# A change to a kernel

A Trainium2 kernel in Tile. Each change is traced through the code before it is run; then its result is given, and at the end why.

## The inputs

From the reference program:

~~~python
kernel_name = 'mk_conv_attn_hybrid_d2_conv_nchw256_2a61af'
~~~

The reference program's inputs, by name, type and shape:

~~~text
x: float32 [8, 256, 32, 32]
L0_conv_norm1_w: float32 [256]
L0_conv_norm1_b: float32 [256]
L0_conv_norm2_w: float32 [256]
L0_conv_norm2_b: float32 [256]
L0_conv_gamma1: float32 [256, 1, 1]
L0_conv_gamma2: float32 [256, 1, 1]
L0_conv_qkv_w: float32 [512, 256]
L0_conv_qkv_g: float32 [512]
L0_conv_qkv_b: float32 [512]
L0_conv_qkv_m: float32 [512]
L0_conv_qkv_v: float32 [512]
L0_conv_pe_w: float32 [256, 1, 3, 3]
L0_conv_pe_g: float32 [256]
L0_conv_pe_b: float32 [256]
L0_conv_pe_m: float32 [256]
L0_conv_pe_v: float32 [256]
L0_conv_proj_w: float32 [256, 256]
L0_conv_proj_g: float32 [256]
L0_conv_proj_b: float32 [256]
L0_conv_proj_m: float32 [256]
L0_conv_proj_v: float32 [256]
L0_conv_pi_w: float32 [1024, 256]
L0_conv_dw_w: float32 [1024, 1, 3, 3]
L0_conv_fft_p: float32 [256, 1, 1, 8, 5]
L0_conv_po_w: float32 [256, 512]
L1_attn_WQ: float32 [256, 256]
L1_attn_WK: float32 [256, 256]
L1_attn_WV: float32 [256, 256]
L1_ffn_Wr: float32 [256, 8]
L1_ffn_br: float32 [8]
L1_ffn_W1: float32 [8, 256, 256]
L1_ffn_b1: float32 [8, 256]
L1_ffn_g1: float32 [8, 256]
L1_ffn_be1: float32 [8, 256]
L1_ffn_m1: float32 [8, 256]
L1_ffn_v1: float32 [8, 256]
L1_ffn_W2: float32 [8, 256, 256]
L1_ffn_b2: float32 [8, 256]
L1_ffn_g2: float32 [8, 256]
L1_ffn_be2: float32 [8, 256]
L1_ffn_m2: float32 [8, 256]
L1_ffn_v2: float32 [8, 256]
L1_ffn_Wo: float32 [8, 256, 256]
L1_ffn_bo: float32 [8, 256]
~~~

## The kernel

This version passes the check below. Parts that the changes do not touch are left out, as marked.

~~~python
import math
from contextlib import ExitStack
import concourse.bass as bass
import concourse.tile as tile
from concourse import mybir
from concourse.masks import make_identity
from concourse._compat import with_exitstack
F32 = mybir.dt.float32
F32R = mybir.dt.float32r
BF16 = mybir.dt.bfloat16
AF = mybir.ActivationFunctionType
ALU = mybir.AluOpType
AX = mybir.AxisListType
PSUM = bass.MemoryType.PSUM
DRAM = bass.MemoryType.DRAM
P = 128
B, C, H, W = 8, 256, 32, 32
N = H * W
HALF = 512
KC = C // P
NH, KD, HD = 4, 32, 64
HID = 2 * C
NE = 8
PS = 8
NT = N // P
QC = 256
BAND = PS * W
BN_EPS = 1e-5
RMS_EPS = 1e-6
LN_EPS = 1e-5
A_EPS = 1e-9
MOE_EPS = 1e-3
_VEC = [
    ("n1w", 2), ("n1b", 2), ("n2w", 2), ("n2b", 2), ("gam1", 2), ("gam2", 2),
    ("qkv_g", 4), ("qkv_b", 4), ("qkv_m", 4), ("qkv_v", 4),
    ("pe_g", 2), ("pe_b", 2), ("pe_m", 2), ("pe_v", 2),
    ("proj_g", 2), ("proj_b", 2), ("proj_m", 2), ("proj_v", 2),
    ("pe_w", 18), ("dw_w", 72),
    ("b1", 16), ("g1", 16), ("be1", 16), ("m1", 16), ("v1", 16),
    ("b2", 16), ("g2", 16), ("be2", 16), ("m2", 16), ("v2", 16),
    ("bo", 16),
]
_VOFF = {}
_n = 0
for _name, _w in _VEC:
# ... lines 46 to 51 stand in the diff
    tc: tile.TileContext,
    x: bass.AP,
    vecs: bass.AP,
    qkv_wT: bass.AP,
    proj_wT: bass.AP,
    pi_wT: bass.AP,
    po_wT: bass.AP,
    fft_pT: bass.AP,
    wqT: bass.AP,
    wkT: bass.AP,
    wvT: bass.AP,
    wr: bass.AP,
    br: bass.AP,
    w1: bass.AP,
    w2: bass.AP,
    wo: bass.AP,
    c_dft: bass.AP,
    c_idft: bass.AP,
    c_sel: bass.AP,
    out: bass.AP,
):
    nc = tc.nc
    xv = x.rearrange("b (k p) h w -> b p k (h w)", p=P)
    ov = out.rearrange("b (k p) h w -> b p k (h w)", p=P)
    const = ctx.enter_context(tc.tile_pool(name="const", bufs=1))
    dram = ctx.enter_context(tc.tile_pool(name="dram", bufs=1, space=DRAM))
    small = ctx.enter_context(tc.tile_pool(name="small", bufs=4))
    vec = const.tile([P, NVEC], F32, name="vec")
    nc.sync.dma_start(vec, vecs)
    def col(name, i=0, n=1):
        o, w = _VOFF[name]
        assert i + n <= w
        return vec[:, o + i : o + i + n]
    def cols(name):
        return col(name, 0, _VOFF[name][1])
    ident = const.tile([P, P], F32, name="ident")
    make_identity(nc, ident)
    mean_c = const.tile([P, P], F32, name="mean_c")
    nc.gpsimd.memset(mean_c, 1.0 / C)
    def const_col(val, name):
        c = const.tile([P, 1], F32, tag=name, name=name)
        nc.gpsimd.memset(c, val)
        return c
    eps_bn = const_col(BN_EPS, "eps_bn")
    eps_rms = const_col(RMS_EPS, "eps_rms")
    eps_ln = const_col(LN_EPS, "eps_ln")
    eps_moe = const_col(MOE_EPS, "eps_moe")
    def bn_fold(g, b, m, v, eps, name, extra=None):
        n = _VOFF[g][1]
        s = const.tile([P, n], F32, tag=f"{name}_s", name=f"{name}_s")
        o = const.tile([P, n], F32, tag=f"{name}_o", name=f"{name}_o")
        nc.scalar.activation(s, cols(v), AF.Sqrt, bias=eps)
        nc.vector.reciprocal(s, s)
        nc.vector.tensor_mul(s, s, cols(g))
        if extra is None:
            nc.vector.tensor_mul(o, cols(m), s)
            nc.vector.tensor_sub(o, cols(b), o)
        else:
            nc.vector.tensor_sub(o, cols(extra), cols(m))
            nc.vector.tensor_mul(o, o, s)
            nc.vector.tensor_add(o, o, cols(b))
        return s, o
    def transpose_rows(p, width, pT, q0, ps_t):
        nj = width // P
        for j0 in range(0, nj, 4):
            jn = min(4, nj - j0)
            tp = ps_t.tile([P, 4, P], F32, tag="tp", name="tp")
# ... lines 119 to 124 stand in the diff
        wpool = l0.enter_context(tc.tile_pool(name="w0", bufs=1))
        one = l0.enter_context(tc.tile_pool(name="one0", bufs=1))
        two = l0.enter_context(tc.tile_pool(name="two0", bufs=2))
        ps_s = l0.enter_context(tc.tile_pool(name="ps_s0", bufs=2, space=PSUM))
        ps_o = l0.enter_context(tc.tile_pool(name="ps_o0", bufs=1, space=PSUM))
        ps_m = l0.enter_context(tc.tile_pool(name="ps_m0", bufs=2, space=PSUM))
        def load_x(b):
            t[b] = two.tile([P, KC, N], F32, tag="t", name="t", bufs=3)
            nc.sync.dma_start(t[b], xv[b])
        load_x(0)
        qkvw = wpool.tile([P, KC, 2 * C], F32, name="qkvw")
        nc.sync.dma_start(qkvw, qkv_wT.rearrange("(k p) o -> p k o", p=P))
        projw = wpool.tile([P, KC, C], F32, name="projw")
        nc.sync.dma_start(projw, proj_wT.rearrange("(k p) o -> p k o", p=P))
        piw = wpool.tile([P, KC, 2 * HID], F32, name="piw")
        nc.sync.dma_start(piw, pi_wT.rearrange("(k p) o -> p k o", p=P))
        pow_ = wpool.tile([P, HID // P, C], F32, name="pow_")
        nc.sync.dma_start(pow_, po_wT.rearrange("(k p) o -> p k o", p=P))
        dft = wpool.tile([P, P], F32, name="dft")
        nc.sync.dma_start(dft, c_dft)
        idft = wpool.tile([P, P], F32, name="idft")
        nc.sync.dma_start(idft, c_idft)
        load_x(1)
        nf = PS * (PS // 2 + 1)
        filt = wpool.tile([P, 2, C], F32, name="filt")
        with tc.tile_pool(name="fset", bufs=1) as fset:
            sel = fset.tile([nf, P], F32, name="sel")
            nc.sync.dma_start(sel, c_sel)
            fp = fset.tile([nf, C], F32, name="fp")
            nc.sync.dma_start(fp, fft_pT)
            fps = ps_m.tile([P, HALF], F32, tag="mm", name="fps")
# ... lines 156 to 168 stand in the diff
        nc.gpsimd.memset(pick, 0.0)
        nc.gpsimd.affine_select(
            out=pick, in_=pick, compare_op=ALU.not_equal, fill=1.0, base=0,
            pattern=[[-1, NH], [0, P]], channel_multiplier=1,
        )
        nc.gpsimd.tensor_copy(pick_m, pick)
        pickr = one.tile([P, NH, HD], F32, tag="full", name="pickr")
        nc.gpsimd.memset(pickr, 0.0)
        for half in range(2):
            nc.gpsimd.affine_select(
                out=pickr, in_=pickr, compare_op=ALU.not_equal, fill=1.0, base=-(4 + 4 * half),
# ... lines 180 to 190 stand in the diff
            return p
        vpad = [padded(f"vpad{i}") for i in range(KC)]
        hpad = [padded(f"hpad{i}") for i in range(2)]
# ... lines 194 to 404 stand in the diff
        nc.sync.dma_start(t[b], t_d[b])
    zpool = ctx.enter_context(tc.tile_pool(name="z", bufs=1))
    wm = ctx.enter_context(tc.tile_pool(name="wm", bufs=1))
    z = [zpool.tile([P, KC, N], F32, tag=f"z{b}", name=f"z{b}") for b in range(B)]
    wrs = wm.tile([P, KC, NE], F32, name="wrs")
    nc.sync.dma_start(wrs, wr.rearrange("(k p) e -> p k e", p=P))
    brs = wm.tile([1, NE], F32, name="brs")
    nc.sync.dma_start(brs, br)
    ones1 = wm.tile([1, P], F32, name="ones1")
    nc.gpsimd.memset(ones1, 1.0)
    wT = wm.tile([NE, N], F32, name="wT")
    def layer_norm(b, work, ps_m):
        for h in range(2):
            hs = slice(h * HALF, (h + 1) * HALF)
            mu = ps_m.tile([P, HALF], F32, tag="mm", name="mu")
            for k in range(KC):
                nc.tensor.matmul(mu, mean_c, t[b][:, k, hs], start=(k == 0), stop=(k == KC - 1))
            sq = work.tile([P, KC, HALF], F32, tag="sq", name="sq")
            for k in range(KC):
                nc.vector.tensor_sub(z[b][:, k, hs], t[b][:, k, hs], mu)
                nc.gpsimd.tensor_mul(sq[:, k, :], z[b][:, k, hs], z[b][:, k, hs])
            var = ps_m.tile([P, HALF], F32, tag="mm", name="var")
            for k in range(KC):
                nc.tensor.matmul(var, mean_c, sq[:, k, :], start=(k == 0), stop=(k == KC - 1))
            r = work.tile([P, HALF], F32, tag="r", name="r")
            nc.scalar.activation(r, var, AF.Sqrt, bias=eps_ln)
            nc.vector.reciprocal(r, r)
            for k in range(KC):
                nc.vector.tensor_mul(z[b][:, k, hs], z[b][:, k, hs], r)
    with ExitStack() as l1:
        wpool = l1.enter_context(tc.tile_pool(name="w1", bufs=1))
        one = l1.enter_context(tc.tile_pool(name="one1", bufs=1))
        two = l1.enter_context(tc.tile_pool(name="two1", bufs=2))
        ps_s = l1.enter_context(tc.tile_pool(name="ps_s1", bufs=2, space=PSUM))
        ps_t = l1.enter_context(tc.tile_pool(name="ps_t1", bufs=2, space=PSUM))
        ps_m = l1.enter_context(tc.tile_pool(name="ps_m1", bufs=2, space=PSUM))
        ws = []
        for nm_, src in (("wq", wqT), ("wk", wkT), ("wv", wvT)):
            w_ = wpool.tile([P, KC, C], F32, tag=nm_, name=nm_)
            nc.sync.dma_start(w_, src.rearrange("(k p) o -> p k o", p=P))
            ws.append(w_)
        wq_s, wk_s, wv_s = ws
        feat = wpool.tile([P, KC, N], F32, name="feat")
        def causal_attention(b):
            layer_norm(b, one, ps_m)
            q = one.tile([P, KC, N], F32, tag="q", name="q")
            kk = one.tile([P, KC, N], F32, tag="k", name="kk")
            for g in range(KC):
                for h in range(2):
                    hs = slice(h * HALF, (h + 1) * HALF)
                    for w_, dst, sc in ((wq_s, q, 1.0 / math.sqrt(C)), (wk_s, kk, 1.0)):
                        pq = ps_m.tile([P, HALF], F32, tag="mm", name="pq1")
                        for k in range(KC):
                            nc.tensor.matmul(
                                pq, w_[:, k, g * P : (g + 1) * P], z[b][:, k, hs], start=(k == 0), stop=(k == KC - 1)
                            )
                        nc.scalar.activation(dst[:, g, hs], pq, AF.Copy, scale=sc)
            v = one.tile([P, NT, C], F32, tag="v", name="v")
            for j in range(0, NT, 2):
                pv = ps_m.tile([P, 2, C], F32, tag="mm", name="pv")
                for i in range(2):
                    js = slice((j + i) * P, (j + i + 1) * P)
                    for k in range(KC):
                        nc.tensor.matmul(pv[:, i, :], z[b][:, k, js], wv_s[:, k, :], start=(k == 0), stop=(k == KC - 1))
                nc.vector.tensor_copy(v[:, j : j + 2, :], pv)
            for qc in range(N // QC):
                nq = QC // P
                pT = one.tile([P, NT, QC], F32, tag="pT", name="pT1")
                for qt in range(nq):
                    i = qc * nq + qt
                    q0 = i * P
                    width = q0 + P
                    s = ps_s.tile([P, N], F32, tag="s", name="s1")
                    for h in range(2):
                        hs = slice(h * HALF, (h + 1) * HALF)
                        for k in range(KC):
                            nc.tensor.matmul(
                                s[:, hs], q[:, k, q0 : q0 + P], kk[:, k, hs], start=(k == 0), stop=(k == KC - 1)
                            )
                    nm = small.tile([P, 1], F32, tag="nm", name="nm1")
                    nc.vector.tensor_reduce(nm, s, AX.X, ALU.max, negate=True)
                    pr = two.tile([P, N], F32, tag="pr", name="pr1")
                    nc.scalar.activation(pr[:, :width], s[:, :width], AF.Exp, bias=nm)
# ... lines 488 to 496 left out
                    sm = small.tile([P, 1], F32, tag="sm", name="sm1")
                    nc.vector.scalar_tensor_tensor(
                        pr[:, :width], s[:, :width], 0.0, pr[:, :width], ALU.not_equal, ALU.mult, accum_out=sm
                    )
                    rs = small.tile([P, 1], F32, tag="rs", name="rs1")
                    nc.vector.tensor_scalar_add(rs, sm, A_EPS)
                    nc.vector.reciprocal(rs, rs)
                    nc.gpsimd.tensor_scalar(pr[:, :width], pr[:, :width], rs, 1.0, ALU.mult, ALU.mult)
                    transpose_rows(pr, width, pT, qt * P, ps_t)
                po = ps_m.tile([P, KC, QC], F32, tag="mm", name="po1")
                nj = (qc + 1) * nq
                for g in range(KC):
                    for j in range(nj):
                        c0 = max(0, j * P - qc * QC)
                        nc.tensor.matmul(
                            po[:, g, c0:], v[:, j, g * P : (g + 1) * P], pT[:, j, c0:], start=(j == 0), stop=(j == nj - 1)
                        )
                tb = t[b][:, :, qc * QC : (qc + 1) * QC]
                nc.vector.tensor_add(tb, tb, po)
        for b in range(B):
            causal_attention(b)
            layer_norm(b, one, ps_m)
# ... lines 519 to 522 left out
        nc.vector.tensor_scalar_mul(feat, feat, 1.0 / B)
        pwT = ps_s.tile([NE, N], F32, tag="s", name="pwT")
        for i in range(NT):
            lg = ps_m.tile([P, NE], F32, tag="mm", name="lg")
# ... lines 527 to 529 left out
            nm = small.tile([P, 1], F32, tag="nm", name="nmg")
            nc.vector.tensor_reduce(nm, lg, AX.X, ALU.max, negate=True)
            ge = small.tile([P, NE], F32, tag="ge", name="ge")
            sm = small.tile([P, 1], F32, tag="sm", name="smg")
            nc.scalar.activation(ge, lg, AF.Exp, bias=nm, accum_out=sm)
            rs = small.tile([P, 1], F32, tag="rs", name="rsg")
            nc.vector.reciprocal(rs, sm)
            nc.vector.tensor_scalar_mul(ge, ge, rs)
            nc.tensor.transpose(pwT[:, i * P : (i + 1) * P], ge, ident)
        nc.vector.tensor_copy(wT, pwT)
    with ExitStack() as l2:
        wp = l2.enter_context(tc.tile_pool(name="we", bufs=2))
        hp = l2.enter_context(tc.tile_pool(name="hp", bufs=2))
        ps = l2.enter_context(tc.tile_pool(name="ps2", bufs=8, space=PSUM))
        s1, o1 = bn_fold("g1", "be1", "m1", "v1", eps_moe, "bn1", extra="b1")
        s2, o2 = bn_fold("g2", "be2", "m2", "v2", eps_moe, "bn2", extra="b2")
        sel8 = hp.tile([NE, NE, P], F32, name="sel8", bufs=1)
# ... lines 547 to 556 left out
        for e in range(NE):
            w1s = wp.tile([P, KC, C], F32, tag="w1s", name="w1s")
            nc.sync.dma_start(w1s, w1[e].rearrange("(k p) o -> p k o", p=P))
            w2s = wp.tile([P, KC, C], F32, tag="w2s", name="w2s")
            nc.sync.dma_start(w2s, w2[e].rearrange("(k p) o -> p k o", p=P))
            wos = wp.tile([P, KC, C], F32, tag="wos", name="wos")
            nc.sync.dma_start(wos, wo[e].rearrange("(k p) o -> p k o", p=P))
            wb = wp.tile([P, N], F32, tag="wb", name="wb")
            for h in range(2):
                hs = slice(h * HALF, (h + 1) * HALF)
                pw = ps.tile([P, HALF], F32, tag="mm", name="pw")
                nc.tensor.matmul(pw, sel8[:, e, :], wT[:, hs], start=True, stop=True)
                nc.scalar.copy(wb[:, hs], pw)
            for b in range(B):
                for h in range(2):
                    hs = slice(h * HALF, (h + 1) * HALF)
                    def layer(dst, w_, src, sc, bi):
                        for g in range(KC):
                            pm = ps.tile([P, HALF], F32, tag="mm", name="pm")
                            for k in range(KC):
                                nc.tensor.matmul(
                                    pm, w_[:, k, g * P : (g + 1) * P], src[:, k, :], start=(k == 0), stop=(k == KC - 1)
                                )
                            c = KC * e + g
                            nc.scalar.activation(
                                dst[:, g, :], pm, AF.Relu, bias=bi[:, c : c + 1], scale=sc[:, c : c + 1]
                            )
                    h1 = hp.tile([P, KC, HALF], F32, tag="h1", name="h1")
                    layer(h1, w1s, z[b][:, :, hs], s1, o1)
                    h2 = hp.tile([P, KC, HALF], F32, tag="h2", name="h2")
                    layer(h2, w2s, h1, s2, o2)
                    for g in range(KC):
                        py = ps.tile([P, HALF], F32, tag="mm", name="pye")
                        for k in range(KC):
                            nc.tensor.matmul(
                                py, wos[:, k, g * P : (g + 1) * P], h2[:, k, :], start=(k == 0), stop=(k == KC - 1)
                            )
                        y = hp.tile([P, HALF], F32, tag="y", name="y", bufs=3)
                        nc.vector.scalar_tensor_tensor(
                            y, py, col("bo", KC * e + g), wb[:, hs], ALU.add, ALU.mult
                        )
                        nc.gpsimd.tensor_add(t[b][:, g, hs], t[b][:, g, hs], y)
# ... lines 599 to 604 left out
def _dft_constants(np):
    ps, nv = PS, PS // 2 + 1
    yy, xx = np.meshgrid(np.arange(ps), np.arange(ps), indexing="ij")
    basis, sel = [], []
    for v in range(nv):
        for u in range(ps):
            edge = v in (0, ps // 2)
            if edge and u > ps // 2:
                continue
            alone = edge and u in (0, ps // 2)
            row = np.zeros((ps, nv))
            row[u, v] += 0.5 if edge else 1.0
            if edge:
                row[(-u) % ps, v] += 0.5
            phase = 2.0 * np.pi * (u * yy + v * xx) / ps
            norm = np.sqrt((1.0 if alone else 2.0) / (ps * ps))
            basis.append(norm * np.cos(phase))
            sel.append(row)
            if not alone:
                basis.append(norm * np.sin(phase))
                sel.append(row)
    n = ps * ps
    basis, sel = np.stack(basis), np.stack(sel).reshape(n, ps * nv)
    dft = np.zeros((ps, 2, ps, 2, n))
    for k in range(2):
        dft[:, k, :, k, :] = basis.transpose(1, 2, 0)
    dft = dft.reshape(2 * n, 2 * n)
    sel = np.concatenate([sel, sel]).T
    return [np.ascontiguousarray(a, dtype=np.float32) for a in (dft, dft.T, sel)]
def kernel(**inputs):
# ... lines 635 to 637 left out
    from concourse import mybir as _mybir
    from concourse.bass_utils import run_bass_kernel_spmd as _run
    i = {k: _np.asarray(v) for k, v in inputs.items()}
    l0, l1 = "L0_conv_", "L1_ffn_"
    perm = _np.arange(C + 2 * NH * KD).reshape(NH, 2 * KD + HD)
    perm = _np.concatenate(
        [perm[:, :KD].reshape(-1), perm[:, KD : 2 * KD].reshape(-1), perm[:, 2 * KD :].reshape(-1)]
# ... lines 645 to 649 left out
    v = {
        "n1w": groups(i[l0 + "norm1_w"]), "n1b": groups(i[l0 + "norm1_b"]),
        "n2w": groups(i[l0 + "norm2_w"]), "n2b": groups(i[l0 + "norm2_b"]),
        "gam1": groups(i[l0 + "gamma1"]), "gam2": groups(i[l0 + "gamma2"]),
        "pe_w": taps(i[l0 + "pe_w"]), "dw_w": taps(i[l0 + "dw_w"]), "bo": groups(i[l1 + "bo"]),
# ... lines 655 to 662 left out
    dft, idft, sel = _dft_constants(_np)
    given = {
        "x": i["x"],
        "vecs": _np.concatenate([v[name] for name, _ in _VEC], axis=1),
# ... lines 667 to 670 left out
        "fft_pT": i[l0 + "fft_p"].reshape(C, -1).T,
# ... lines 672 to 679 left out
        "c_dft": dft,
        "c_idft": idft,
# ... lines 682 to 684 left out
    arrays, args = {}, []
    for name in _ARRAYS:
        a = _np.ascontiguousarray(given[name])
        arrays[f"in_{name}_dram"] = a
        args.append(nc.dram_tensor(f"in_{name}_dram", a.shape, _mybir.dt.from_np(a.dtype), kind="ExternalInput").ap())
    args.append(nc.dram_tensor("out_0_dram", (B, C, H, W), F32, kind="ExternalOutput").ap())
    with _tile.TileContext(nc) as tc:
        conv_attn_hybrid_kernel(tc, *args)
    r = _run(nc, [arrays], core_ids=[0])
    return r.results[0]["out_0_dram"]
~~~

## The check

Each version is built for the chip and then run in the instruction-level simulator with its race detector on. The run must end, and the outputs must be finite and agree with the reference within bounds. A version can fail by a data race, a semaphore race, a deadlock, NaN or inf, wrong values, a read of memory that it has not written, or a refusal by the build. The simulator fills memory that was never written with NaN and refuses most reads of bytes that still belong to an earlier tile. Tile gives a tile its slot at its first write; tiles of one tag take their slots in the order in which the code first writes them, while other ready work may be reordered; a deadlock over slots is found when the kernel is built.

## Change 1, to the kernel above

~~~diff
--- before.py
+++ after.py
@@ -46,6 +46,14 @@
     _VOFF[_name] = (_n, _w)
     _n += _w
 NVEC = _n
+class InOrder:
+    def __init__(self, tc, engine):
+        self._tc, self._engine = tc, engine
+    def __getattr__(self, name):
+        method = getattr(self._engine, name)
+        def call(*args, **kwargs):
+            return self._tc.keep_in_program_order(method(*args, **kwargs))
+        return call
 @with_exitstack
 def conv_attn_hybrid_kernel(
     ctx: ExitStack,
@@ -119,6 +127,7 @@
             for j in range(jn):
                 nc.tensor.transpose(tp[:, j, :], p[:, (j0 + j) * P : (j0 + j + 1) * P], ident)
             nc.scalar.copy(pT[:, j0 : j0 + jn, q0 : q0 + P], tp[:, :jn, :])
+    pe, act, dve, pool = (InOrder(tc, e) for e in (nc.tensor, nc.scalar, nc.vector, nc.gpsimd))
     t_d = [dram.tile([P, KC, N], F32, tag=f"td{b}", name=f"td{b}") for b in range(B)]
     t = [None] * B
     with ExitStack() as l0:
@@ -156,13 +165,34 @@
             nc.tensor.matmul(fps[:, :C], sel, fp, start=True, stop=True)
             nc.vector.tensor_copy(filt[:, 0, :], fps[:, :C])
             nc.vector.tensor_copy(filt[:, 1, :], fps[:, :C])
+        def through(w, bname, n, name):
+            ps = ps_m.tile([P, HALF], F32, tag="mm", name="thr")
+            for g in range(n):
+                for k in range(KC):
+                    nc.tensor.matmul(
+                        ps[:, g : g + 1], w[:, k, g * P : (g + 1) * P], col(bname, k), start=(k == 0), stop=(k == KC - 1)
+                    )
+            r = const.tile([P, n], F32, tag=name, name=name)
+            nc.vector.tensor_copy(r, ps[:, :n])
+            return r
         qkv_s, qkv_o = bn_fold("qkv_g", "qkv_b", "qkv_m", "qkv_v", eps_bn, "qkv")
+        qkv_n = through(qkvw, "n1b", 4, "qkv_n")
+        nc.vector.tensor_mul(qkv_n, qkv_n, qkv_s)
+        nc.vector.tensor_add(qkv_o, qkv_o, qkv_n)
         nc.vector.tensor_scalar_mul(qkv_s[:, 0:1], qkv_s[:, 0:1], KD ** -0.5)
         nc.vector.tensor_scalar_mul(qkv_o[:, 0:1], qkv_o[:, 0:1], KD ** -0.5)
         pe_s, pe_o = bn_fold("pe_g", "pe_b", "pe_m", "pe_v", eps_bn, "pe")
+        pe_w = const.tile([P, KC, 9], F32, name="pe_w")
+        for g in range(KC):
+            nc.vector.tensor_scalar_mul(pe_w[:, g, :], col("pe_w", 9 * g, 9), pe_s[:, g : g + 1])
         proj_s, proj_o = bn_fold("proj_g", "proj_b", "proj_m", "proj_v", eps_bn, "proj")
         nc.vector.tensor_mul(proj_s, proj_s, cols("gam1"))
         nc.vector.tensor_mul(proj_o, proj_o, cols("gam1"))
+        ng = HID // P
+        pi_o = through(piw, "n2b", 2 * ng, "pi_o")
+        dw_w = cols("dw_w").rearrange("p (g k) -> p g k", k=9)
+        dw_o = const.tile([P, 2 * ng], F32, name="dw_o")
+        nc.vector.tensor_mul(dw_o, pi_o, dw_w[:, :, 4])
         pick_m = wpool.tile([P, NH, P], F32R, name="pick_m")
         pick_r = wpool.tile([P, NH // 2, P], F32R, name="pick_r")
         pick = one.tile([P, NH, P], F32, tag="full", name="pick")
@@ -180,11 +210,8 @@
                 pattern=[[-1, NH], [0, HD]], channel_multiplier=1,
             )
         nc.gpsimd.tensor_copy(pick_r.rearrange("p a (b c) -> p (a b) c", c=HD), pickr)
-        stat = []
-        for i in range(2):
-            st = wpool.tile([P, N], F32R, name=f"stat{i}")
-            nc.gpsimd.memset(st.bitcast(F32), 0.0)
-            stat.append(st)
+        stat = wpool.tile([P, N], F32R, name="stat")
+        nc.gpsimd.memset(stat.bitcast(F32), 0.0)
         def padded(name):
             p = one.tile([P, H + 2, W + 2], F32, tag=name, name=name)
             nc.gpsimd.memset(p, 0.0)
@@ -194,211 +221,321 @@
         def interior(p, h):
             r = H // 2
             return p[:, 1 + h * r : 1 + (h + 1) * r, 1 : 1 + W]
-        def dwconv(dst, p, wname, g):
-            d3 = dst.rearrange("p (h w) -> p h w", w=W)
-            for k in range(9):
-                src = p[:, k // 3 : k // 3 + H, k % 3 : k % 3 + W]
-                wk = col(wname, 9 * g + k)
-                if k == 0:
-                    nc.vector.tensor_scalar_mul(d3, src, wk)
-                else:
-                    nc.vector.scalar_tensor_tensor(d3, src, wk, d3, ALU.mult, ALU.add)
-        def rms_norm(b, wname, bname):
-            xn = one.tile([P, KC, N], F32, tag="xn", name="xn")
+        def rows(ap):
+            return ap.rearrange("p (h w) -> p h w", w=W)
+        def tap(dst, p, w, k):
+            src = p[:, k // 3 : k // 3 + H, k % 3 : k % 3 + W]
+            dve.scalar_tensor_tensor(rows(dst), src, w[:, k : k + 1], rows(dst), ALU.mult, ALU.add)
+        OTHERS = (0, 1, 2, 3, 5, 6, 7, 8)
+        def rms_norm(b, wname, xn):
             for h in range(2):
                 hs = slice(h * HALF, (h + 1) * HALF)
-                sq = two.tile([P, KC, HALF], F32, tag="sq", name="sq", bufs=1)
-                for k in range(KC):
-                    nc.gpsimd.tensor_mul(sq[:, k, :], t[b][:, k, hs], t[b][:, k, hs])
+                sq = one.tile([P, KC, HALF], F32, tag="full", name="sq")
+                act.activation(sq, t[b][:, :, hs], AF.Square)
                 ms = ps_m.tile([P, HALF], F32, tag="mm", name="ms")
                 for k in range(KC):
-                    nc.tensor.matmul(ms, mean_c, sq[:, k, :], start=(k == 0), stop=(k == KC - 1))
-                r = two.tile([P, HALF], F32, tag="r", name="r", bufs=1)
-                nc.scalar.activation(r, ms, AF.Sqrt, bias=eps_rms)
-                nc.vector.reciprocal(r, r)
+                    pe.matmul(ms, mean_c, sq[:, k, :], start=(k == 0), stop=(k == KC - 1))
+                r = two.tile([P, HALF], F32, tag="rs", name="r")
+                act.activation(r, ms, AF.Sqrt, bias=eps_rms)
+                yield 2.0
+                dve.reciprocal(r, r)
                 for k in range(KC):
-                    nc.vector.tensor_mul(xn[:, k, hs], t[b][:, k, hs], r)
-                    nc.scalar.activation(
-                        xn[:, k, hs], xn[:, k, hs], AF.Identity, bias=col(bname, k), scale=col(wname, k)
-                    )
-            return xn
+                    dve.scalar_tensor_tensor(xn[:, k, hs], t[b][:, k, hs], col(wname, k), r, ALU.mult, ALU.mult)
+                yield 3.0
         def conv1x1(ps, w, o0, src, hs):
             for k in range(KC):
-                nc.tensor.matmul(
+                pe.matmul(
                     ps, w[:, k, o0 : o0 + P], src[:, k, hs], start=(k == 0), stop=(k == KC - 1)
                 )
-        def attention(b):
-            xn = rms_norm(b, "n1w", "n1b")
-            qst = one.tile([P, NH, N], F32R, tag="qst", name="qst")
-            kst = one.tile([P, NH, N], F32R, tag="kst", name="kst")
-            o = one.tile([P, KC, N], F32, tag="o", name="o")
-            for g in range(4):
-                full = one.tile([P, N], F32, tag="full", name="full") if g < 2 else o[:, g - 2, :]
-                for h in range(2):
-                    hs = slice(h * HALF, (h + 1) * HALF)
-                    pq = ps_m.tile([P, HALF], F32, tag="mm", name="pq")
-                    conv1x1(pq, qkvw, g * P, xn, hs)
-                    dst = full[:, hs]
-                    nc.scalar.activation(
-                        dst, pq, AF.Identity, bias=qkv_o[:, g : g + 1], scale=qkv_s[:, g : g + 1]
-                    )
-                    if g >= 2:
-                        nc.gpsimd.tensor_copy(interior(vpad[g - 2], h), dst.rearrange("p (h w) -> p h w", w=W))
-                if g < 2:
-                    hi = one.tile([P, N], F32R, tag="hi", name="hi")
-                    nc.gpsimd.tensor_copy(hi, full)
-                    lo = one.tile([P, N], F32R, tag="lo", name="lo")
-                    nc.gpsimd.tensor_sub(lo, full, hi.bitcast(F32))
-                    for r in range(4):
-                        src, dst = ((hi, lo, hi, lo)[r], qst) if g == 0 else ((hi, hi, lo, lo)[r], kst)
-                        for hd in range(NH):
-                            nc.sync.dma_start(
-                                dst[r * KD : (r + 1) * KD, hd, :].bitcast(F32), src[hd * KD : (hd + 1) * KD, :].bitcast(F32)
-                            )
-            vT = one.tile([P, NT, C], F32, tag="vT", name="vT")
+        att = {}
+        hid_of = {}
+        xn2 = {}
+        def qkv_group(b, g, dst):
+            for h in range(2):
+                hs = slice(h * HALF, (h + 1) * HALF)
+                pq = ps_m.tile([P, HALF], F32, tag="mm", name="pq")
+                conv1x1(pq, qkvw, g * P, att[b]["xn"], hs)
+                act.activation(dst[:, hs], pq, AF.Identity, bias=qkv_o[:, g : g + 1], scale=qkv_s[:, g : g + 1])
+                yield 1.7
+        def queries_keys(b):
+            att[b] = {"xn": one.tile([P, KC, N], F32, tag="xn", name="xn")}
+            yield from rms_norm(b, "n1w", att[b]["xn"])
+            for g in range(2):
+                full = one.tile([P, N], F32, tag="full", name="full")
+                yield from qkv_group(b, g, full)
+                hi = one.tile([P, N], F32R, tag=f"hi{g}", name="hi")
+                pool.tensor_copy(hi, full)
+                lo = one.tile([P, N], F32R, tag=f"lo{g}", name="lo")
+                pool.tensor_sub(lo, full, hi.bitcast(F32))
+                att[b][g] = (hi, lo)
+        def stack(b):
+            for g in range(2):
+                hi, lo = att[b][g]
+                name = ("qst", "kst")[g]
+                att[b][name] = st = one.tile([P, NH, N], F32R, tag=name, name=name)
+                for r in range(4):
+                    src = (hi, lo, hi, lo)[r] if g == 0 else (hi, hi, lo, lo)[r]
+                    for hd in range(NH):
+                        nc.sync.dma_start(
+                            st[r * KD : (r + 1) * KD, hd, :].bitcast(F32), src[hd * KD : (hd + 1) * KD, :].bitcast(F32)
+                        )
+        def values(b):
+            vT = att[b]["vT"] = one.tile([P, NT, C], F32, tag="vT", name="vT")
             for g in range(KC):
+                full = one.tile([P, N], F32, tag="full", name="vfull")
+                yield from qkv_group(b, 2 + g, full)
+                pool.tensor_copy(vpad[g][:, 1 : 1 + H, 1 : 1 + W], rows(full))
                 for j0 in range(0, NT, 4):
                     tp = ps_m.tile([P, 4, P], F32, tag="mm", name="tpv")
                     for j in range(4):
-                        nc.tensor.transpose(tp[:, j, :], o[:, g, (j0 + j) * P : (j0 + j + 1) * P], ident)
-                    nc.vector.tensor_copy(vT[:, j0 : j0 + 4, g * P : (g + 1) * P], tp)
+                        pe.transpose(tp[:, j, :], full[:, (j0 + j) * P : (j0 + j + 1) * P], ident)
+                    act.copy(vT[:, j0 : j0 + 4, g * P : (g + 1) * P], tp)
+                    yield 0.5
+        def v_conv(b):
+            o = att[b]["o"] = one.tile([P, KC, N], F32, tag="o", name="o")
             for g in range(KC):
-                dwconv(o[:, g, :], vpad[g], "pe_w", g)
-                nc.scalar.activation(
-                    o[:, g, :], o[:, g, :], AF.Identity, bias=pe_o[:, g : g + 1], scale=pe_s[:, g : g + 1]
-                )
-            yield
-            st = stat[b % 2]
+                mid = vpad[g][:, 1 : 1 + H, 1 : 1 + W]
+                act.activation(rows(o[:, g, :]), mid, AF.Identity, bias=pe_o[:, g : g + 1], scale=pe_w[:, g, 4:5])
+            for g in range(KC):
+                for k in OTHERS:
+                    tap(o[:, g, :], vpad[g], pe_w[:, g, :], k)
+                    yield 1.3
+        def maxima(b):
+            qst, kst = att[b]["qst"], att[b]["kst"]
             nq = HALF // P
-            for half in range(2):
-                tq = ps_m.tile([P, 4, P], F32, tag="mm", name="tq")
-                for i in range(nq):
-                    qt = half * nq + i
-                    qs = slice(qt * P, (qt + 1) * P)
-                    sg = small.tile([P, 3, NH], F32, tag="sg", name="sg")
-                    sm = small.tile([P, NH], F32, tag="sm", name="sm")
-                    for hd in range(NH):
-                        s = ps_s.tile([P, N], F32, tag="s", name="sa")
-                        for h in range(2):
-                            hs = slice(h * HALF, (h + 1) * HALF)
-                            nc.tensor.matmul(s[:, hs], qst[:, hd, qs], kst[:, hd, hs], start=True, stop=True)
-                        nm = sg[:, 0, hd : hd + 1]
-                        nc.vector.tensor_reduce(nm.bitcast(F32R), s, AX.X, ALU.max, negate=True)
-                        junk = two.tile([P, N], BF16, tag="junk", name="junk")
-                        nc.scalar.activation(junk, s, AF.Exp, bias=nm, accum_out=sm[:, hd : hd + 1])
-                    nc.vector.reciprocal(sm, sm)
-                    nc.vector.tensor_copy(sg[:, 1, :].bitcast(F32R), sm)
-                    nc.vector.tensor_sub(sg[:, 2, :].bitcast(F32R), sm, sg[:, 1, :])
-                    nc.tensor.transpose(tq[: 3 * NH, i, :], sg.rearrange("p a b -> p (a b)"), ident)
-                    yield
-                nc.vector.tensor_copy(
-                    st[: 3 * NH, half * HALF : (half + 1) * HALF].rearrange("p (a b) -> p a b", b=P), tq[: 3 * NH]
-                )
-            for half in range(2):
-                qs = slice(half * HALF, (half + 1) * HALF)
-                po = [ps_o.tile([P, HALF], F32, tag=f"po{i}", name=f"po{i}") for i in range(NH // 2)]
-                for j in range(NT):
-                    ks = slice(j * P, (j + 1) * P)
-                    for pair in range(NH // 2):
-                        s = ps_s.tile([P, 2, HALF], F32, tag="s", name="sb")
-                        for i in range(2):
-                            hd = 2 * pair + i
-                            nc.tensor.matmul(s[:, i, :], kst[:, hd, ks], qst[:, hd, qs], start=True, stop=False)
-                            nc.tensor.matmul(s[:, i, :], pick_m[:, hd, :], st[:, qs], start=False, stop=True)
-                        pT = two.tile([P, 2, HALF], F32, tag="pT", name="pT", bufs=3)
-                        nc.scalar.activation(pT, s, AF.Exp)
-                        for i in range(2):
-                            hd = 2 * pair + i
-                            nc.tensor.matmul(
-                                po[pair][i * HD : (i + 1) * HD, :],
-                                vT[:, j, hd * HD : (hd + 1) * HD],
-                                pT[:, i, :],
-                                start=(j == 0),
-                                stop=(j == NT - 1),
-                            )
-                    if j % 2:
-                        yield
+            tq = {}
+            late = []
+            def sums(qt, sg, sm):
+                half, i = divmod(qt, nq)
+                if i == 0:
+                    tq[half] = ps_o.tile([P, 4, P], F32, tag="po0", name="tq")
+                dve.reciprocal(sm, sm)
+                dve.tensor_copy(sg[:, 1, :].bitcast(F32R), sm)
+                dve.tensor_sub(sg[:, 2, :].bitcast(F32R), sm, sg[:, 1, :])
+                pe.transpose(tq[half][: 3 * NH, i, :], sg.rearrange("p a b -> p (a b)"), ident)
+                if i == nq - 1:
+                    dve.tensor_copy(
+                        stat[: 3 * NH, half * HALF : (half + 1) * HALF].rearrange("p (a b) -> p a b", b=P),
+                        tq[half][: 3 * NH],
+                    )
+            for qt in range(NT):
+                qs = slice(qt * P, (qt + 1) * P)
+                sg = small.tile([P, 3, NH], F32, tag="sg", name="sg")
+                sm = small.tile([P, NH], F32, tag="sm", name="sm")
+                for hd in range(NH):
+                    s = ps_s.tile([P, N], F32, tag="s", name="sa")
+                    for h in range(2):
+                        hs = slice(h * HALF, (h + 1) * HALF)
+                        pe.matmul(s[:, hs], qst[:, hd, qs], kst[:, hd, hs], start=True, stop=True)
+                    nm = sg[:, 0, hd : hd + 1]
+                    dve.tensor_reduce(nm.bitcast(F32R), s, AX.X, ALU.max, negate=True)
+                    act.activation(s, s, AF.Exp, bias=nm, accum_out=sm[:, hd : hd + 1])
+                    if hd == 1 and late:
+                        sums(*late.pop())
+                    yield 1.35
+                late.append((qt, sg, sm))
+            sums(*late.pop())
+        def attend(b, half):
+            qst, kst, vT = (att[b][n] for n in ("qst", "kst", "vT"))
+            qs = slice(half * HALF, (half + 1) * HALF)
+            po = [ps_o.tile([P, HALF], F32, tag=f"po{i}", name=f"po{i}") for i in range(NH // 2)]
+            def product(j, pair, pT):
+                for i in range(2):
+                    hd = 2 * pair + i
+                    pe.matmul(
+                        po[pair][i * HD : (i + 1) * HD, :],
+                        vT[:, j, hd * HD : (hd + 1) * HD],
+                        pT[:, i, :],
+                        start=(j == 0),
+                        stop=(j == NT - 1),
+                    )
+            late = None
+            rss = []
+            for j in range(NT):
+                ks = slice(j * P, (j + 1) * P)
                 for pair in range(NH // 2):
-                    rb = ps_m.tile([P, HALF], F32, tag="mm", name="rb")
-                    nc.tensor.matmul(rb, pick_r[:, pair, :], st[:, qs], start=True, stop=True)
-                    rs = two.tile([P, HALF], F32, tag="rs", name="rs", bufs=1)
-                    nc.scalar.copy(rs, rb)
-                    nc.vector.tensor_mul(rs, po[pair], rs)
-                    nc.vector.tensor_add(o[:, pair, qs], o[:, pair, qs], rs)
-            for g in range(KC):
-                for h in range(2):
-                    hs = slice(h * HALF, (h + 1) * HALF)
+                    s = ps_s.tile([P, 2, HALF], F32, tag="s", name="sb")
+                    for i in range(2):
+                        hd = 2 * pair + i
+                        pe.matmul(s[:, i, :], kst[:, hd, ks], qst[:, hd, qs], start=True, stop=False)
+                        pe.matmul(s[:, i, :], pick_m[:, hd, :], stat[:, qs], start=False, stop=True)
+                    pT = two.tile([P, 2, HALF], F32, tag="pT", name="pT")
+                    act.activation(pT, s, AF.Exp)
+                    if late:
+                        product(*late)
+                    late = (j, pair, pT)
+                    if j == NT - 2:
+                        rb = ps_m.tile([P, HALF], F32, tag="mm", name="rb")
+                        pe.matmul(rb, pick_r[:, pair, :], stat[:, qs], start=True, stop=True)
+                        rs = two.tile([P, HALF], F32, tag="rs", name="rs")
+                        act.copy(rs, rb)
+                        rss.append(rs)
+                    yield 1.8
+            product(*late)
+            o = att[b]["o"]
+            for pair, rs in enumerate(rss):
+                dve.tensor_mul(rs, po[pair], rs)
+                dve.tensor_add(o[:, pair, qs], o[:, pair, qs], rs)
+            yield 1.0
+        def project(b):
+            for h in range(2):
+                hs = slice(h * HALF, (h + 1) * HALF)
+                for g in range(KC):
                     pp = ps_m.tile([P, HALF], F32, tag="mm", name="pp")
-                    conv1x1(pp, projw, g * P, o, hs)
+                    conv1x1(pp, projw, g * P, att[b]["o"], hs)
                     a = two.tile([P, HALF], F32, tag="ev", name="a")
-                    nc.scalar.activation(
+                    act.activation(
                         a, pp, AF.Identity, bias=proj_o[:, g : g + 1], scale=proj_s[:, g : g + 1]
                     )
-                    nc.gpsimd.tensor_add(t[b][:, g, hs], t[b][:, g, hs], a)
-        def ffn(b):
-            xn = rms_norm(b, "n2w", "n2b")
-            yield
-            ng = HID // P
-            hid = []
+                    pool.tensor_add(t[b][:, g, hs], t[b][:, g, hs], a)
+                    yield 1.7
+        def norm2(b):
+            xn2[b] = one.tile([P, KC, N], F32, tag="xn2", name="xn2")
+            yield from rms_norm(b, "n2w", xn2[b])
+        def open_group(b, n):
+            pad = hpad[n % 2]
+            if n < ng:
+                dst = two.tile([P, N], F32, tag="hid", name="x1", bufs=ng + 1)
+            else:
+                dst = two.tile([P, N], F32, tag="conv", name="conv", bufs=3)
+            for h in range(2):
+                hs = slice(h * HALF, (h + 1) * HALF)
+                ph = ps_m.tile([P, HALF], F32, tag="mm", name="ph")
+                conv1x1(ph, piw, n * P, xn2[b], hs)
+                act.activation(interior(pad, h), rows(ph), AF.Identity, bias=pi_o[:, n : n + 1])
+                act.activation(dst[:, hs], ph, AF.Identity, bias=dw_o[:, n : n + 1], scale=dw_w[:, n, 4:5])
+            return pad, dst
+        def hidden(b, lead):
+            cur = None
+            for i, us in enumerate(lead):
+                if i == 11:
+                    cur = open_group(b, 0)
+                yield us
+            if cur is None:
+                cur = open_group(b, 0)
+            hid = hid_of[b] = {"h": [], "out": [], "done": 0, "gelu": False}
+            for n in range(2 * ng):
+                pad, dst = cur
+                for i, k in enumerate(OTHERS):
+                    if i == 3 and n + 1 < 2 * ng:
+                        if n + 2 == 2 * ng:
+                            gelu(b)
+                        cur = open_group(b, n + 1)
+                    tap(dst, pad, dw_w[:, n, :], k)
+                    yield 1.3
+                hid["h"].append(dst)
+                gate(b)
+        def gate(b):
+            hid = hid_of[b]
+            if hid["gelu"]:
+                while ng + hid["done"] < len(hid["h"]):
+                    g = hid["done"]
+                    prod = two.tile([P, N], F32, tag="hid", name="hid", bufs=ng + 1)
+                    blocks = prod.rearrange("p (n k r c) -> p k n r c", r=PS, k=2, c=W // 2)
+                    a, b2 = (hid["h"][j].rearrange("p (n r k c) -> p k n r c", r=PS, k=2, c=W // 2) for j in (g, ng + g))
+                    for k in range(2):
+                        pool.tensor_mul(blocks[:, k], a[:, k], b2[:, k])
+                    hid["out"].append(prod)
+                    hid["done"] += 1
+        def gelu(b):
+            hid = hid_of[b]
+            if hid["gelu"]:
+                return
+            assert len(hid["h"]) >= ng
             for g in range(ng):
-                halves = []
-                for side in range(2):
-                    og = side * ng + g
-                    pad = hpad[side]
-                    for h in range(2):
-                        hs = slice(h * HALF, (h + 1) * HALF)
-                        ph = ps_m.tile([P, HALF], F32, tag="mm", name="ph")
-                        conv1x1(ph, piw, og * P, xn, hs)
-                        nc.scalar.copy(interior(pad, h), ph.rearrange("p (h w) -> p h w", w=W))
-                    dst = two.tile([P, N], F32, tag="conv", name="conv", bufs=3)
-                    dwconv(dst, pad, "dw_w", og)
-                    halves.append(dst.rearrange("p (n r k c) -> p k n r c", r=PS, k=2, c=W // 2))
-                    yield
-                act = two.tile([P, N], F32, tag="hid", name="hid", bufs=ng)
-                blocks = act.rearrange("p (n k r c) -> p k n r c", r=PS, k=2, c=W // 2)
-                for k in range(2):
-                    nc.scalar.activation(blocks[:, k], halves[0][:, k], AF.Gelu)
-                    nc.gpsimd.tensor_mul(blocks[:, k], blocks[:, k], halves[1][:, k])
-                hid.append(act)
-            for n in range(H // PS):
+                act.activation(hid["h"][g], hid["h"][g], AF.Gelu)
+            hid["gelu"] = True
+            gate(b)
+        def spectrum(b):
+            hid = hid_of[b]["out"]
+            nb = H // PS
+            def first(n):
                 pz = ps_m.tile([P, 2, C], F32, tag="mm", name="pz")
                 for k in range(2):
                     for g in range(ng):
-                        nc.tensor.matmul(
-                            pz[:, k, :], hid[g][:, (2 * n + k) * P : (2 * n + k + 1) * P], pow_[:, g, :], start=(g == 0), stop=(g == ng - 1)
-                        )
+                        blk = hid[g][:, (2 * n + k) * P : (2 * n + k + 1) * P]
+                        pe.matmul(pz[:, k, :], blk, pow_[:, g, :], start=(g == 0), stop=(g == ng - 1))
                 z = two.tile([P, 2, C], F32, tag="ev", name="zf")
-                nc.scalar.copy(z, pz)
+                act.copy(z, pz)
+                return z
+            def second(z):
                 pf = ps_m.tile([P, 2, C], F32, tag="mm", name="pf")
-                nc.tensor.matmul(pf, dft, z, start=True, stop=True)
-                gf = two.tile([P, 2, C], F32, tag="gf", name="gf")
-                nc.vector.tensor_mul(gf, pf, filt)
-                py = ps_m.tile([P, KC, PS, 2, W // 2], F32, tag="mm", name="py")
+                pe.matmul(pf, dft, z, start=True, stop=True)
+                gf = two.tile([P, 2, C], F32, tag="rs", name="gf")
+                dve.tensor_mul(gf, pf, filt)
+                return gf
+            def third(n, gf):
+                py = ps_o.tile([P, KC, PS, 2, W // 2], F32, tag="po1", name="py")
                 for g in range(KC):
                     for k in range(2):
-                        nc.tensor.matmul(
-                            py[:, g, :, k, :], gf[:, k, g * P : (g + 1) * P], idft, start=True, stop=True
-                        )
+                        pe.matmul(py[:, g, :, k, :], gf[:, k, g * P : (g + 1) * P], idft, start=True, stop=True)
                 for g in range(KC):
                     tb = t[b][:, g, n * BAND : (n + 1) * BAND]
-                    nc.vector.scalar_tensor_tensor(
+                    dve.scalar_tensor_tensor(
                         tb, py[:, g].rearrange("p r k c -> p (r k c)"), col("gam2", g), tb, ALU.mult, ALU.add
                     )
-                yield
-        for _ in attention(0):
-            pass
-        load_x(2)
-        for b in range(B):
-            steps = ffn(b)
-            if b + 1 < B:
-                for i, _ in enumerate(attention(b + 1)):
-                    if i % 4 != 3:
-                        next(steps, None)
-            for _ in steps:
-                pass
+            z, gf = {}, {}
+            for n in range(nb + 2):
+                if n < nb:
+                    z[n] = first(n)
+                    yield 3.5
+                if 1 <= n <= nb:
+                    gf[n - 1] = second(z.pop(n - 1))
+                    yield 0.9
+                if n >= 2:
+                    third(n - 2, gf.pop(n - 2))
+                    yield 0.9
             nc.sync.dma_start(t_d[b], t[b])
             if b + 3 < B:
                 load_x(b + 3)
+        def together(main, side, ratio):
+            a = s = 0.0
+            for us in main:
+                a += us
+                while side is not None and s < ratio * a:
+                    step = next(side, None)
+                    if step is None:
+                        side = None
+                    else:
+                        s += step
+            for _ in side or ():
+                pass
+        def stage_a(i):
+            if i >= 1:
+                yield from norm2(i - 1)
+            if i >= 2:
+                yield from spectrum(i - 2)
+        def stage_b(i):
+            yield from attend(i, 0)
+            if i + 1 < B:
+                yield from queries_keys(i + 1)
+            yield from attend(i, 1)
+            if i >= 1:
+                gelu(i - 1)
+            if i + 1 < B:
+                stack(i + 1)
+            yield from project(i)
+            if i + 1 < B:
+                yield from values(i + 1)
+        for _ in queries_keys(0):
+            pass
+        stack(0)
+        for _ in values(0):
+            pass
+        load_x(2)
+        for i in range(B):
+            together(maxima(i), stage_a(i), 0.8)
+            if i == 0:
+                together(stage_b(i), v_conv(i), 0.5)
+            else:
+                together(stage_b(i), hidden(i - 1, v_conv(i)), 1.2)
+        for _ in stage_a(B):
+            pass
+        for _ in hidden(B - 1, ()):
+            pass
+        gelu(B - 1)
+        for _ in spectrum(B - 1):
+            pass
     resid = ctx.enter_context(tc.tile_pool(name="resid", bufs=1))
     for b in range(B):
         t[b] = resid.tile([P, KC, N], F32, tag=f"t{b}", name=f"t{b}")
~~~

### Trace

**Step 1, the hunks in order.**
- `InOrder` forwards each engine call and passes its result to `tc.keep_in_program_order`.
- `pe, act, dve, pool` wrap the four engines.
- `through` puts a weight times bias product into an `mm` bank. New const tiles: `qkv_n`, `pi_o`, `pe_w`, `dw_o`.
- `stat` drops from two tiles to one.
- `dwconv` becomes a centre activation plus eight `tap`s. `rms_norm` loses its bias, and takes `full` for `sq` and `rs` for `r`.
- Attention splits into `queries_keys`, `stack`, `values`, `v_conv`, `maxima`, `attend`, `project`. Tags `hi0/hi1/lo0/lo1`, `xn2` are new; `tq` moves to `po0`; `junk` goes; `pT` has 2 slots.
- The FFN splits into `norm2`, `hidden`, `gate`, `gelu`, `spectrum`. `hid` has 5 slots, `conv` 3, `gf` uses `rs`, `py` uses `po1`.
- `together` interleaves generators by time budget.

**Step 2, bias folding.** Before, q = s·W(t·r·w + n1b) + o. Now `qkv_n` = W·n1b, times `qkv_s`, added to `qkv_o`, and all this before the `KD ** -0.5` scaling of column 0. It is equal. `through` runs n = 4 or 8 columns in one bank. Each column closes its two-matmul group before the next `start=True`, and that clears bits, not data, as the Trainium skill's PSUM page states. For the FFN, the pad interior gets ph + `pi_o`, and `dst` starts as w4·ph + `pi_o`·w4, which is w4·(ph + `pi_o`). Borders stay zero, as before. `dw_w` is 72 = 8·9 columns, so `dw_w[:, :, 4]` is [P, 8] and matches `pi_o`. For `pe`, weights are multiplied by `pe_s` and the start value carries `pe_o`: equal.

**Step 3, is `o` initialised before use and complete before `project`?** The `v_conv` generator first runs after the main generator's first yield: a = 1.8, so s = 0 < 0.9 (i = 0) or 2.16. Both centre activations are emitted then. `attend(i, 0)` adds to `o` only after 16 yields. Taps only add, so mixing with attention's additions is harmless. `v_conv` totals 16·1.3 = 20.8. At `project`, a = 29.8 + 16.8 + 29.8 = 76.4. The budget is 38.2 at ratio 0.5, so all taps are emitted. For i = 7, a = 59.6 and the budget is 71.5. `values(i + 1)` overwrites `vpad` after this point only.

**Step 4, does the assert in `gelu` hold?** For i = 1..6, `gelu(i-1)` is reached at budget 91.7. Subtracting 20.8 leaves 70.9, or 6.8 groups of 10.4. For i = 7: 50.7, or 4.87 groups. Four groups are appended in each case, and `hid_of` exists. The in-place Gelu touches `h[0..3]` only, whose taps are complete; later groups are multiplicands only.

**Step 5, `conv` with 3 slots.** Groups 4, 5, 6 fill them. Group 7 opens inside n = 6 at tap index 3. `n + 2 == 2 * ng` calls `gelu` first, or it has already run. `gate` has then emitted products 0 and 1, the last readers of groups 4 and 5. Group 7's slot is released by earlier code.

**Step 6, `hid` with 5 slots.** x1_0..3 take four and prod0 the fifth. prod1 takes x1_0's slot, whose last reader is prod0; prod2 and prod3 follow alike. The next image's x1_0 takes x1_3's slot, and its x1_1 needs prod0's, read by `spectrum(i-2)` in `stage_a(i)`. That stage is exhausted by `together` before `hidden(i-1)` starts. No slot depends on later code.

**Step 7, the other shared tags.** `full` (1 slot): `sq` is consumed before its yield. In stage b only main uses it, in stage a only the side. `rs` (2): attend holds two until its end while the side uses none; `spectrum` holds gf[n-1] and gf[n-2], the latter last read in `third` before the next trip. `ev` (2): z[n] and z[n-1]. `pT` (2): the current one and `late`, whose product is emitted before the next allocation. `xn2` is rewritten by `norm2(i-1)` after `hidden(i-2)` ended. `hpad[(n+1)%2]` is rewritten at tap 3 of n, when n-1 is finished.

**Step 8, PSUM.** `ps_s` has 2·2 banks, `ps_m` 2, `po0` and `po1` 2: eight. `tq` on `po0` meets only `py` on `po1` during `maxima`. tq[1] first appears in `sums(4)`, emitted within qt = 5, after `sums(3)` copied tq[0]. `act.activation(s, s, ...)` writes fp32 in PSUM, legal for ScalarE; the reduce reads `s` earlier and is a tracked dependency. The two `po` halves start groups in different quadrants. `mm` tiles are each evacuated by instructions emitted beside them, except across no yield that holds two.

**Step 9, `t` slots and stacking.** t[0..2] are loaded before the loop. `spectrum(0)` at i = 2 stores t[0] and loads t[3] before `queries_keys(3)` in stage b. At i = 7 `spectrum(5)` runs, then `stage_a(8)` does `norm2(7)` and `spectrum(6)`, then `hidden(7)`, `spectrum(7)`: all eight images are stored. `stack(i+1)` rewrites `qst`/`kst` after `attend(i, 1)`; the hi/lo sources have one tag per group, so both survive until it. The single `stat` is rewritten in `maxima(i+1)`, after every reader, and tracked.

**Step 10, space.** The big pools: w0 28672, one0 4096 + 18496 + 16384 + 32768 + 16384 + 16384 = 104512, two0 24576 + 4096 + 20480 + 12288 + 8192 + 4096 = 73728. The sum is 206912 before padding. The old version gives 32768 + 88128 + 86016 = 206912, the same. Const is about 3 KB, small under 0.8 KB, fset 1536: about 212300 against about 212,800. New const adds 152 bytes before padding. It fits.

**Step 11, operands.** `pool` calls touch SBUF only: `full`, `hi`, `lo`, `vpad`, `t`, `a`, `hid["h"]`, `prod`. `scalar_tensor_tensor` in `rms_norm` has two SBUF inputs, all at partition 0. `together` drains the side with `for _ in side or ()`; generators are truthy. `act` as an engine no longer collides with the old tile name. `keep_in_program_order` is not shown, and the Trainium skill does not say what it does; its name only adds edges in code order, and steps 5 to 9 show code order has no slot cycle.

**Step 12, weighing.** No fault was found. The riskiest new access is `open_group(b, 7)` on a reused `conv` slot, closed by `if n + 2 == 2 * ng: gelu(b)`. Next is `project` reading `o`, closed by the budget of 38.2 against 20.8. The remaining doubt is the unseen builder method and the thin space margin. The forecast is a pass.

Verdict before the run: it passes the check (chance of passing: 84 in 100).

### Result

The version passed the check. It also gave the right result on a Trainium2 chip.

## Why change 1 passed

A near version deadlocked:

~~~text
DeadlockException: Deadlock detected!
Tile x1_7715 (needed by I-7720, InstActivation from kernel.py::55) is waiting for a slot of tag 'hid' of pool 'two0' (bufs=5); all of that tag's slots are held by hid_7593, hid_7633, hid_7655, hid_7666, x1_7690.
Tile pz_7729 (needed by I-7730, InstMatmult from kernel.py::55) is waiting for a slot of tag 'mm' of pool 'ps_m0' (bufs=2); all of that tag's slots are held by ph_7716, ph_7721.
If the tiles on a line above must be live at the same time, raise bufs= for their tag or give some of them another tag.
  line 827, in kernel: with _tile.TileContext(nc) as tc:
~~~

From that version to this one:

~~~diff
--- before.py
+++ after.py
@@ -530,7 +530,8 @@
             else:
                 together(stage_b(i), hidden(i - 1, v_conv(i)), 1.2)
-        for _ in norm2(B - 1):
+        for _ in stage_a(B):
             pass
-        together(hidden(B - 1, ()), spectrum(B - 2), 0.5)
+        for _ in hidden(B - 1, ()):
+            pass
         gelu(B - 1)
         for _ in spectrum(B - 1):
~~~

The tightest place is tag `hid`: five slots shared by four `x1` tiles and four products per image. After an image is gated, x1_0 of the next can take the slot of the old x1_3, but x1_1 needs the slot of the first product, which all four `first(n)` calls in `spectrum` read. In each loop trip from i = 2 on, `stage_a(i)` emits `spectrum(i - 2)` in full before `hidden(i - 1)` starts. At the tail, `for _ in stage_a(B):` does the same before `hidden(B - 1, ())`.

The near version instead ran `together(hidden(B - 1, ()), spectrum(B - 2), 0.5)`. After three taps the main side has spent 3.9, so the side's budget is 1.95, and one step of 3.5 has met it: only `first(0)` is emitted. `open_group` then asks for a second `x1`. The message shows x1_7715 waiting while four `hid` tiles and x1_7690 hold the slots. pz_7729, likely from `first(1)`, waits for an `mm` slot held by ph_7716 and ph_7721. Those banks are freed only after the activations into x1_7715, which needs the first product's readers: a cycle. The rule, from the message and the code, is that a slot must be freed by work that does not itself wait for the new tile.

The trace in hindsight. The forecast was right. Step 6 decided it: next "x1_1 needs prod0's", with `spectrum` exhausted before `hidden`. Step 9 carried it to the tail with `stage_a(8)`; step 12 then named the `conv` slot as riskiest and left `hid` out. One count is loose, true only as a lower bound. Step 4 says "Four groups are appended in each case"; at i = 1..6 the budget gives six finished groups, and four only at i = 7. The assert holds either way. The space total of 206912 for the three big pools recounts correctly before padding. Step 11 guessed from its name what `keep_in_program_order` does; its body is not printed. The result settles that the space fits and that this use of the method builds and runs.

To carry over. When two generators that share a tag are interleaved by a time budget, check at each new tile, in the tail calls too, that the readers of the slot it reuses are already emitted and do not wait behind it through another tag such as `mm`.
